# A change to a kernel

A Trainium2 kernel in Tile for eight cores. Each change is traced through the code before it is run; then its result is given, and at the end why.

## The inputs

From the reference program:

~~~python
kernel_name = 'mk_seq_postln_d1_jaxref_r4_a902ff'
_drawn_inputs = setup_float32
def setup_float32(seed: int=0):
    np.random.seed(seed)
    _w = jnp.asarray
    def _L0_attn_setup():
        import jax, jax.numpy as jnp
        import numpy as np
        DIM = 256
        N_HEADS = 16
        HEAD_DIM = DIM // N_HEADS
        SCALE = HEAD_DIM ** (-0.5)
        key = jax.random.key(0)
        k1, k2, k3 = jax.random.split(key, 3)
        x = jax.random.normal(k1, (4, 512, DIM), dtype=jnp.float32)
        w_qkv = jax.random.normal(k2, (DIM, 3 * DIM), dtype=jnp.float32) * DIM ** (-0.5)
        w_proj = jax.random.normal(k3, (DIM, DIM), dtype=jnp.float32) * DIM ** (-0.5)
        b_proj = jnp.zeros((DIM,), dtype=jnp.float32)
        return {'x': x, 'w_qkv': w_qkv, 'w_proj': w_proj, 'b_proj': b_proj}
    _L0_attn_in = _L0_attn_setup()
    def _L0_ffn_setup():
        import jax, jax.numpy as jnp
        import numpy as np
        B, C, D = (2, 512, 256)
        I = 512
        E, K = (8, 2)
        CF = 1.25
        key = jax.random.key(0)
        k1, k2, k3, k4 = jax.random.split(key, 4)
        scale = 0.02
        return {'hidden_states': jax.random.normal(k1, (B, C, D), jnp.float32), 'Wg': jax.random.normal(k2, (E, D), jnp.float32) * scale, 'W1': jax.random.normal(k3, (E, D, 2 * I), jnp.float32) * scale, 'W2': jax.random.normal(k4, (E, I, D), jnp.float32) * scale}
    _L0_ffn_in = _L0_ffn_setup()
    _d = {'L0_attn_x': _L0_attn_in['x'], 'L0_attn_w_qkv': _L0_attn_in['w_qkv'], 'L0_attn_w_proj': _L0_attn_in['w_proj'], 'L0_attn_b_proj': _L0_attn_in['b_proj'], 'L0_ffn_Wg': _L0_ffn_in['Wg'], 'L0_ffn_W1': _L0_ffn_in['W1'], 'L0_ffn_W2': _L0_ffn_in['W2']}
    _x0 = _d['L0_attn_x']
    _d['L0_attn_x'] = jax.random.normal(jax.random.fold_in(jax.random.key(0), 1), (32, 512, 256), dtype=_x0.dtype)
    del _x0
    return _d
def setup_float32(seed=0):
    import zlib
    import numpy as np
    out = dict(_drawn_inputs(seed))
    spreads = {'L0_attn_b_proj': (0.0, 0.1)}
    factors = {'L0_ffn_Wg': 3.652, 'L0_ffn_W1': 3.188, 'L0_ffn_W2': 3.181}
    for name, (base, spread) in spreads.items():
        noise = np.random.default_rng([zlib.crc32(name.encode()), seed]).standard_normal(out[name].shape)
        drawn = base * np.exp(spread * noise) if base else spread * noise
        out[name] = jnp.asarray(drawn.astype(out[name].dtype))
    for name, factor in factors.items():
        out[name] = (out[name] * factor).astype(out[name].dtype)
    return out
def setup_inputs():
    return {k: jnp.asarray(v).astype(jnp.bfloat16) for k, v in setup_float32(0).items()}
~~~

## The kernel

This version passes the check below.

~~~python
from concourse import mybir, bass
from concourse.bass import IndirectOffsetOnAxis
from concourse.ap import dram_disjoint_views
from concourse.libnrt import PhysicalAddress
from concourse.replica_groups import get_dma_mask_from_physical, logical_to_physical_core_id
BF = mybir.dt.bfloat16
F32 = mybir.dt.float32
I32 = mybir.dt.int32
U32 = mybir.dt.uint32
AF = mybir.ActivationFunctionType
ALU = mybir.AluOpType
AX = mybir.AxisListType
ET = mybir.EngineType
EPS = 1e-5
NB = 4
NT = 16
NU = 2
UOF = [0, 0, 0, 1]
UB0 = [UOF.index(u) for u in range(NU)]
UBL = [NB - 1 - UOF[::-1].index(u) for u in range(NU)]
UT0 = [4 * b for b in UB0]
UT = [4 * UOF.count(u) for u in range(NU)]
R = 128 * max(UT)
R1 = R + 128
NJ = [2 * n + 7 for n in UT]
NJM = max(NJ)
TRASH = 256 * max(UT)
W = 260
CAP = 5120
DEN_LO = 1e-24
DEN_HI = 1e33
HP = 400
SYNC = mybir.DependencyInfo(mybir.DependencyClass.Sync, mybir.DependencyReason.DATA)
NOSYNC = mybir.DependencyInfo(mybir.DependencyClass.NoSync, mybir.DependencyReason.DATA)
WHY = "the value is clamped or a count where it is made"
def input_shard_spec():
    return {"L0_attn_x": (("core_a", "core_b", "hbm"), None, None)}
def kernel(tc, ins, outs):
    nc = tc.nc
    x_d = ins["L0_attn_x"]
    wqkv_d = ins["L0_attn_w_qkv"]
    wp_d = ins["L0_attn_w_proj"]
    bp_d = ins["L0_attn_b_proj"]
    wg_d = ins["L0_ffn_Wg"]
    w1_d = ins["L0_ffn_W1"]
    w2_d = ins["L0_ffn_W2"]
    out = outs[0]
    from contextlib import ExitStack
    st = ExitStack()
    cp = st.enter_context(tc.sbuf_pool(name="const", bufs=1))
    ps = st.enter_context(tc.tile_pool(name="ps", bufs=1, space=bass.MemoryType.PSUM))
    dr = st.enter_context(tc.tile_pool(name="dr", bufs=1, space=bass.MemoryType.DRAM))
    def pm(shape, dt=F32):
        return ps.tile(shape, dt, tag="m", bufs=3, name="m")
    V, G, S, P = nc.vector, nc.gpsimd, nc.scalar, nc.tensor
    ident = cp.tile([128, 128], BF, name="ident")
    G.memset(ident[:], 0.0)
    G.affine_select(out=ident[:], in_=ident[:], compare_op=ALU.not_equal, fill=1.0, base=0,
                    pattern=[[-1, 128]], channel_multiplier=1)
    x_sb = [cp.tile([128, 4, 256], BF, name=f"x_sb{b}") for b in range(NB)]
    def load_x(b):
        nc.sync.dma_start(out=x_sb[b][:], in_=x_d[b].rearrange("(t p) d -> p t d", p=128))
    load_x(0)
    wq_raw = cp.tile([128, 2, 768], BF, name="wq_raw")
    nc.scalar.dma_start(out=wq_raw[:], in_=wqkv_d.rearrange("(c p) f -> p c f", p=128))
    for b in range(1, NB):
        load_x(b)
    wp_pad = cp.tile([128, 4, 264], BF, name="wp_pad")
    G.memset(wp_pad[:], 0.0)
    wp_v = wp_d.rearrange("(m q a p r) d -> p q r m a d", m=2, q=2, a=2, p=2)
    wg_raw = cp.tile([8, 256], BF, name="wg_raw")
    brow = cp.tile([1, 8], BF, name="brow")
    bias = cp.tile([128, 256], BF, name="bias")
    bT = cp.tile([128, 2], BF, name="bT")
    for j in range(4):
        for m in range(2):
            nc.sync.dma_start(out=wp_pad[32 * j:32 * j + 16, 2 * m:2 * m + 2, 0:256], in_=wp_v[j // 2][j % 2][:, m])
    nc.sync.dma_start(out=wg_raw[:], in_=wg_d[:, :])
    nc.sync.dma_start(out=bias[:], in_=bp_d[:].unsqueeze(0).to_broadcast([128, 256]))
    nc.sync.dma_start(out=bT[:], in_=bp_d.rearrange("(c p) -> p c", p=128))
    hrow = cp.tile([128, 4], F32, name="hrow")
    for a in range(4):
        V.tensor_reduce(hrow[:, a:a + 1], ident[:].rearrange("p (j a r) -> p j a r", a=4, r=16)[:, :, a, :],
                        axis=AX.XY, op=ALU.add)
    v_aug = [cp.tile([128, 4, 16, 32], BF, name=f"v_aug{b}") for b in range(2)]
    for b in range(2):
        G.memset(v_aug[b][:], 1.0)
    upper = cp.tile([128, 128], BF, name="upper")
    G.memset(upper[:], 0.0)
    G.affine_select(out=upper[:], in_=upper[:], compare_op=ALU.is_ge, fill=1.0, base=0,
                    pattern=[[-1, 128]], channel_multiplier=1)
    ones = cp.tile([128, 128], BF, name="ones")
    V.memset(ones[:], 1.0)
    it = cp.tile([128, 8], I32, name="it")
    G.iota(it[:], pattern=[[-1, 8]], base=8, channel_multiplier=0)
    w8 = cp.tile([128, 8], F32, name="w8")
    V.tensor_copy(w8[:], it[:])
    i8 = cp.tile([128, 8], F32, name="i8")
    V.tensor_scalar(i8[:], w8[:], -1.0, 8.0, op0=ALU.mult, op1=ALU.add)
    er = cp.tile([128, 8], F32, name="er")
    V.tensor_scalar(er[:], i8[:], float(R1), None, op0=ALU.mult)
    negh = cp.tile([128, 4], F32, name="negh")
    V.memset(negh[:], -0.5)
    itj = cp.tile([128, NJM], I32, name="itj")
    G.iota(itj[:], pattern=[[1, NJM]], base=0, channel_multiplier=0)
    jt = cp.tile([128, NJM], F32, name="jt")
    V.tensor_copy(jt[:], itj[:])
    itr = cp.tile([128, 8, 8], I32, name="itr")
    G.iota(itr[:], pattern=[[1, 8], [-1, 8]], base=0, channel_multiplier=0)
    tri = cp.tile([128, 8, 8], F32, name="tri")
    V.tensor_scalar(tri[:], itr[:], 0.0, None, op0=ALU.is_gt)
    reset = cp.tile([128, 8, 5], F32, name="reset")
    V.memset(reset[:], 1.0)
    V.memset(reset[:, :, 0:1], 0.0)
    zero = cp.tile([128, 15, W], BF, name="zero")
    V.memset(zero[:], 0.0)
    V.tensor_scalar(zero[:, :, 257], jt[:, 0:15], 16.0, float(TRASH), op0=ALU.mult, op1=ALU.add)
    xf = cp.tile([128, NT, W // 2], F32, name="xf")
    x1 = xf[:].bitcast(BF)
    itt = cp.tile([128, NT], I32, name="itt")
    for u in range(NU):
        G.iota(itt[:, UT0[u]:UT0[u] + UT[u]], pattern=[[256, UT[u]]], base=0, channel_multiplier=2)
    V.tensor_copy(xf[:, :, 128], itt[:])
    mv = cp.tile([128, NT, 2], F32, name="mv")
    rstd = cp.tile([128, NT], F32, name="rstd")
    lraw = cp.tile([128, NT, 8], F32, name="lraw")
    den = cp.tile([128, NB, 4, 16], F32, name="den")
    oh = [cp.tile([128, NT, 8], F32, name=f"oh{k}") for k in range(2)]
    dl = cp.tile([128, NT], F32, name="dl")
    slot = cp.tile([128, NT, 8], F32, name="slot")
    tidx = cp.tile([128, NT, 8], U32, name="tidx")
    tval = cp.tile([128, NT, 8], F32, name="tval")
    gt = [cp.tile([128, NT], F32, name=f"gt{k}") for k in range(2)]
    cum = [cp.tile([128, 8, 5], F32, name=f"cum{b}") for b in range(NB)]
    cnt = [c[:, :, 4] for c in cum]
    wreg = [cp.tile([1, NJ[u]], I32, name=f"wreg{u}") for u in range(NU)]
    rreg = [cp.tile([1, NJ[u]], I32, name=f"rreg{u}") for u in range(NU)]
    ej = [cp.tile([128, NJ[u]], F32, name=f"ej{u}") for u in range(NU)]
    wall = cp.tile([128, 8, 3072], BF, name="wall")
    wallf = wall[:].rearrange("p e f -> p (e f)")
    xs_d = [dr.tile([8 * R1 + 7 * 128, W], BF, name=f"xs_d{u}") for u in range(NU)]
    yt_d = [dr.tile([TRASH + 16 * 15, 256], BF, name=f"yt_d{u}") for u in range(NU)]
    for u in range(NU):
        nc.sync.dma_start(out=xs_d[u][8 * R1:, :].rearrange("(i p) d -> p i d", p=128), in_=zero[:, 8:15, :])
    xviews = [dram_disjoint_views(xs_d[u], 8) for u in range(NU)]
    wgT = cp.tile([128, 2, 8], BF, name="wgT")
    swg = cp.tile([128, 8], F32, name="swg")
    def setup_proj():
        for c in range(2):
            t = pm([128, 8], BF)
            P.transpose(t[:], wg_raw[:, 128 * c:128 * c + 128], ident[0:8, 0:8])
            V.tensor_copy(wgT[:, c, :], t[:])
        yield 500
        for g in range(4):
            t = pm([128, 2, 128], BF)
            for c in range(2):
                P.transpose(t[:, c, :], wp_pad[:, g, 128 * c:128 * c + 128], ident[:])
            wpT = ap.tile([128, 2, 128], BF, name="wpT", bufs=2)
            V.tensor_copy(wpT[:], t[:])
            yield 500
            t2 = pm([128, 8])
            for c in range(2):
                P.matmul(t2[:], lhsT=wpT[:, c, :], rhs=wgT[:, c, :], start=c == 0, stop=c == 1)
            V.tensor_copy(wp_pad[:, g, 256:264], t2[:])
        yield 500
        t = pm([1, 8])
        for c in range(2):
            P.matmul(t[:], lhsT=bT[:, c:c + 1], rhs=wgT[:, c, :], start=c == 0, stop=c == 1)
        V.tensor_copy(brow[:], t[:])
        t = pm([128, 8])
        for c in range(2):
            P.matmul(t[:], lhsT=ones[:], rhs=wgT[:, c, :], start=c == 0, stop=c == 1)
        V.tensor_scalar(swg[:], t[:], -1.0, None, op0=ALU.mult)
        yield 200
    def clear_xs(u, tag):
        er_ = rp.tile([1, 8], I32, name="crow", bufs=1)
        V.tensor_copy(er_[:], cnt[UBL[u]][0:1])
        yield
        rr = nc.values_load_multi_w_load_instructions(er_[:], engines=[ET.SP], min_val=0, max_val=8 * R1 - 128,
                                                      skip_runtime_bounds_check_because=WHY)[1]
        for e, r in enumerate(rr):
            i = nc.sync.dma_start(out=xviews[u][e][bass.ds(r, 128), :], in_=zero[:, e, :])
            tc.declare_no_dep(i.ins, group=f"scatter{u}{tag}", reason="no assignment has a slot there")
    def weights():
        for e in range(8):
            for c in range(2):
                yield wall[:, e, 1024 * c:1024 * c + 1024], w1_d[e][128 * c:128 * c + 128, :]
            yield wall[:, e, 2048:3072].rearrange("p (c d) -> p c d", c=4), w2_d[e].rearrange("(c p) d -> p c d", p=128)
    weight_pieces = list(weights())
    def load_weights(n=1):
        for dst, src in [weight_pieces.pop(0) for _ in range(min(n, len(weight_pieces)))]:
            i = G.dma_start(out=dst, in_=src)
            if "qk" in T:
                tc.add_manual_dep(i.ins, T["qk"].ins.name, SYNC, reason="small transfers stay quick")
    T = {"guard": False, "here": 0, "credit": 0}
    def few(n, g):
        return g if T["guard"] else n
    def prep_items(b):
        def xt():
            xT = ap.tile([128, 2, 512], BF, name="xT", bufs=few(3, 1))
            T["xT", b] = xT
            for c in range(2):
                t = pm([128, 512], BF)
                for k in range(4):
                    P.transpose(t[:, 128 * k:128 * k + 128], x_sb[b][:, k, 128 * c:128 * c + 128], ident[:])
                (S.copy if b == 0 and c else V.tensor_copy)(xT[:, c, :], t[:])
                yield 512
        def v(k):
            xT = T["xT", b]
            t = pm([128, 2, 256])
            for s in range(2):
                for c in range(2):
                    P.matmul(t[:, s, :], lhsT=xT[:, c, 128 * (k + s):128 * (k + s) + 128], rhs=wq_raw[:, c, 512:768],
                             start=c == 0, stop=c == 1)
                    yield 256
            V.tensor_copy(v_aug[b % 2][:, k:k + 2, :, 0:16], t[:].rearrange("p s (h r) -> p s h r", r=16))
        def q(m):
            if m == 0:
                T["q", b] = ap.tile([128, 2, 512], BF, name="q", bufs=2)
            t = pm([128, 512])
            for c in range(2):
                P.matmul(t[:], lhsT=wq_raw[:, c, 128 * m:128 * m + 128], rhs=T["xT", b][:, c, :], start=c == 0, stop=c == 1)
                yield 512
            V.tensor_copy(T["q", b][:, m, :], t[:])
        def k(m):
            if m == 0:
                T["k", b] = ap.tile([128, 8, 512], BF, name="k", bufs=2)
            t = pm([128, 512])
            for c in range(2):
                P.matmul(t[:], lhsT=wq_raw[:, c, 256 + 128 * m:384 + 128 * m], rhs=T["xT", b][:, c, :], start=c == 0, stop=c == 1)
                yield 512
            kf = ap.tile([128, 512], BF, name="kf", bufs=few(2, 1))
            (S.copy if b == 0 and m == 0 else V.tensor_copy)(kf[:], t[:])
            for a in range(4):
                (G if a > 1 and b % 2 else V).tensor_scalar(T["k", b][:, 4 * m + a, :], kf[:], hrow[:, a:a + 1], None, op0=ALU.mult)
        return dict(x=xt(), q0=q(0), k0=k(0), v0=v(0), v2=v(2), q1=q(1), k1=k(1))
    def prep_order(d):
        return [d[k] for k in ("x", "q0", "k0", "v0", "v2", "q1", "k1")]
    queue = []
    dq = []
    def need(*key):
        while not T.get(key):
            assert dq, key
            small()
    def small(n=1):
        while dq and n > 0:
            try:
                next(dq[0])
                n -= 1
            except StopIteration:
                dq.pop(0)
    def pump(cols):
        T["credit"] = min(T["credit"] + cols, cols)
        while queue and T["credit"] > 0:
            try:
                T["credit"] -= next(queue[0])
            except StopIteration:
                queue.pop(0)
    def drain():
        run(*queue)
        queue.clear()
        T["credit"] = 0
    def run(*gens):
        for g in gens:
            for _ in g:
                pass
    def prep_guard(b):
        xT = T["xT", b]
        indcol = ap.tile([128, 1], F32, name="indcol")
        V.tensor_reduce(indcol[:], ident[:].rearrange("p (j r) -> p j r", r=32)[:, :, 16], axis=AX.X, op=ALU.add)
        pads = []
        for i in range(2):
            dst = ap.tile([128, 8, 512], BF, name="k", bufs=2)
            for g in range(4):
                m, a = g // 2, g % 2
                w = ap.tile([128, 2, 4, 32], BF, name="wpad", bufs=1)
                V.memset(w[:], 0.0)
                for c in range(2):
                    for j in range(4):
                        h = 256 * i + 128 * m + 64 * (j % 2) + 32 * a + 16 * (j // 2)
                        V.tensor_copy(w[:, c, j, 0:16], wq_raw[:, c, h:h + 16])
                t = pm([128, 512])
                for c in range(2):
                    P.matmul(t[:], lhsT=w[:, c].rearrange("p j r -> p (j r)"), rhs=xT[:, c, :], start=c == 0, stop=c == 1)
                if i == 0:
                    V.tensor_copy(dst[:, g, :], t[:])
                else:
                    V.tensor_scalar(dst[:, g, :], t[:], indcol[:], None, op0=ALU.add)
            pads.append(dst)
        qT, kT = pads
        for qt in range(4):
            mx = ap.tile([128, 16], F32, name="mx", bufs=1)
            for h in range(16):
                g, j = h // 4, h % 4
                t = pm([128, 512])
                P.matmul(t[:], lhsT=qT[32 * j:32 * j + 32, g, 128 * qt:128 * qt + 128],
                         rhs=kT[32 * j:32 * j + 32, g, :], start=True, stop=True)
                V.tensor_reduce(mx[:, h:h + 1], t[:], axis=AX.X, op=ALU.max)
            mm = ap.tile([128, 16, 32], BF, name="mm", bufs=1)
            V.memset(mm[:], 0.0)
            V.tensor_scalar(mm[:, :, 16], mx[:], -1.0, None, op0=ALU.mult)
            t = pm([128, 4, 128], BF)
            for g in range(4):
                P.transpose(t[:, g, :], mm[:, 4 * g:4 * g + 4, :].rearrange("p j r -> p (j r)"), ident[:])
            V.tensor_tensor(qT[:, 0:4, 128 * qt:128 * qt + 128], qT[:, 0:4, 128 * qt:128 * qt + 128], t[:], op=ALU.add)
        T["q", b], T["k", b] = qT, kT
    def attention(b, plan, guard=False):
        pend = None
        def av_step(g, kc, es):
            if kc == 0:
                T["av"] = ps.tile([128, 512], F32, tag="av", bufs=1, name="av")
            av = T["av"]
            for j in range(4):
                P.matmul(av[32 * j:32 * j + 32, :], lhsT=v_aug[b % 2][:, kc, 8 * (g // 2) + 4 * (j % 2) + 2 * (g % 2) + j // 2, :],
                         rhs=es[j // 2][:, j % 2, :], start=kc == 0, stop=kc == 3)
            if kc == 3:
                a = ap.tile([128, 512], F32, name="avs", bufs=few(5, 3))
                V.tensor_copy(a[:], av[:])
                if guard:
                    run(normalise(b, g, a))
                else:
                    dq.insert(T["here"], normalise(b, g, a))
                    T["here"] += 1
        def normalise(b, g, a):
            rt, rf = [ap.tile([128, 512], F32, name="rf", bufs=few(3, 1)) for _ in range(2)]
            V.transpose(rt[:], a[:])
            yield
            V.tensor_copy(den[:, b, g, :], rt[:].rearrange("p (c r) -> p c r", r=32)[:, :, 16])
            rc = ap.tile([128, 16], F32, name="rc", bufs=2)
            V.reciprocal(rc[:], rt[:].rearrange("p (c r) -> p c r", r=32)[:, :, 16])
            V.transpose(rf[:].rearrange("p (c r) -> p c r", r=32), rc[:].unsqueeze(2).to_broadcast([128, 16, 32]))
            yield
            oT = ap.tile([128, 512], BF, name="oT", bufs=few(6, 4))
            (G if b < 2 else V).tensor_tensor(oT[:], a[:], rf[:], op=ALU.mult)
            T["oT", b, g] = oT
            if not guard:
                T["here"] -= 1
            yield
        steps = [(g, kc) for g in range(4) for kc in range(4)]
        def scores(g, kc, pr):
            if True:
                sc = ps.tile([128, 2, 512], F32, tag="sc", bufs=2, name="sc")
                for jj in range(2):
                    if guard:
                        rows, gq, gk = slice(32 * (2 * pr + jj), 32 * (2 * pr + jj) + 32), g, g
                    else:
                        rows, gq, gk = slice(64 * jj, 64 * jj + 64), g // 2, 2 * g + pr
                    T["qk"] = P.matmul(sc[:, jj, :], lhsT=T["k", b][rows, gk, 128 * kc:128 * kc + 128],
                             rhs=T["q", b][rows, gq, :], start=True, stop=True)
                e = ap.tile([128, 2, 512], BF, name="e", bufs=few(6, 4))
                S.activation(e[:], sc[:], AF.Exp, scale=0.25)
            return e
        for s, (g, kc) in enumerate(steps):
            for w in plan.get(s, []):
                if callable(w):
                    w()
                else:
                    queue.append(w)
            e0 = scores(g, kc, 0)
            pump(440)
            small(5 if b == NB - 1 else 2)
            e1 = scores(g, kc, 1)
            if pend:
                av_step(*pend)
            load_weights()
            pend = (g, kc, [e0, e1])
            pump(400)
            small(3 if b == NB - 1 else 1)
            if plan.get("drain") == s:
                drain()
        av_step(*pend)
    def tail_items(b, tag=""):
        def residual():
            xb = ap.tile([128, 4, 256], F32, name="xb", bufs=1)
            G.tensor_tensor(xb[:], x_sb[b][:], bias[:].unsqueeze(1).to_broadcast([128, 4, 256]), op=ALU.add)
            T["xb", b] = xb
            yield 0
        def proj(k):
            n = 4 * b + k
            xT = T["xT", b]
            y = pm([128, 264])
            for g in range(4):
                P.matmul(y[:], lhsT=T["oT", b, g][:, 128 * k:128 * k + 128], rhs=wp_pad[:, g, :], start=g == 0, stop=False)
                yield 264
            P.matmul(y[:, 256:264], lhsT=ones[0:1, :], rhs=brow[:], start=False, stop=False)
            for c in range(2):
                P.matmul(y[:, 256:264], lhsT=xT[:, c, 128 * k:128 * k + 128], rhs=wgT[:, c, :], start=False, stop=c == 1)
            yield 100
            z = ap.tile([128, 256], F32, name="z1", bufs=4)
            T["z1", n] = z
            V.tensor_tensor(z[:], y[:, 0:256], T["xb", b][:, k, :], op=ALU.add)
            V.tensor_copy(lraw[:, n, :], y[:, 256:264])
            if k == 3:
                dq.append(post(b, tag))
        return [residual()] + [proj(k) for k in range(4)]
    def post(b, tag):
        sl = slice(4 * b, 4 * b + 4)
        bn = rp.tile([128, 4, 6], F32, name="bn", bufs=2)
        for k in range(4):
            V.bn_stats(bn[:, k, :], T["z1", 4 * b + k][:])
            if k % 2:
                yield
        for k in range(4):
            V.bn_aggr(mv[:, 4 * b + k, :], bn[:, k, :])
        ve = rp.tile([128, 4], F32, name="ve", bufs=2)
        V.tensor_scalar(ve[:], mv[:, sl, 1], EPS, None, op0=ALU.add)
        G.tensor_tensor(rstd[:, sl], ve[:], negh[:], op=ALU.pow)
        yield
        for n in range(4 * b, 4 * b + 4):
            V.scalar_tensor_tensor(lraw[:, n, :], swg[:], mv[:, n, 0:1], lraw[:, n, :], op0=ALU.mult, op1=ALU.add)
        yield
        for n in range(4 * b, 4 * b + 4):
            V.max(tval[:, n, :], lraw[:, n, :])
        for n in range(4 * b, 4 * b + 4):
            V.max_index(tidx[:, n, :], tval[:, n, :], lraw[:, n, :])
        yield
        r = route(b, tag)
        for _ in range(2):
            next(r)
            yield
        for n in range(4 * b, 4 * b + 4):
            (G if b < 2 else V).tensor_scalar(x1[:, n, 0:256], T["z1", n][:], mv[:, n, 0:1], rstd[:, n:n + 1],
                                                    op0=ALU.subtract, op1=ALU.mult)
            if n % 2:
                yield
        yield from r
        if b == UBL[UOF[b]]:
            yield from table(UOF[b], tag)
    def bc(a, n=4):
        return a.unsqueeze(2).to_broadcast([128, n, 8])
    def bce(a, n=4):
        return a.unsqueeze(1).to_broadcast([128, n, 8])
    def t8(name, n=4):
        return rp.tile([128, n, 8], F32, name=name, bufs=1)
    def tn(name, n=4):
        return rp.tile([128, n], F32, name=name, bufs=1)
    def route(b, tag):
        u, sl = UOF[b], slice(4 * b, 4 * b + 4)
        first = b == UB0[u]
        V.tensor_copy(cum[b][:, :, 0], er[:] if first else cnt[b - 1])
        idx = rp.tile([128, 4, 2], F32, name="idx", bufs=1)
        V.tensor_copy(idx[:], tidx[:, sl, 0:2])
        V.tensor_copy(xf[:, sl, 129], tidx[:, sl, 0])
        for k in range(2):
            V.tensor_tensor(oh[k][:, sl, :], bce(i8[:]), bc(idx[:, :, k]), op=ALU.is_equal)
        yield
        sel = rp.tile([128, 4, 8], BF, name="sel", bufs=1)
        V.tensor_tensor(sel[:], oh[0][:, sl, :], oh[1][:, sl, :], op=ALU.add)
        V.tensor_tensor(dl[:, sl], tval[:, sl, 1], tval[:, sl, 0], op=ALU.subtract)
        for _ in range({1: 12, 2: 7}.get(b, 3)):
            yield
        pre = pm([128, 2, 4, 8])
        P.matmul(pre[:, 0].rearrange("p t e -> p (t e)"), lhsT=upper[:], rhs=sel[:].rearrange("p t e -> p (t e)"), start=True, stop=True)
        P.matmul(pre[:, 1].rearrange("p t e -> p (t e)"), lhsT=ones[:], rhs=sel[:].rearrange("p t e -> p (t e)"), start=True, stop=True)
        yield
        c5 = rp.tile([128, 8, 5], F32, name="c5", bufs=1)
        V.tensor_copy(c5[:, :, 0], cum[b][:, :, 0])
        V.tensor_copy(c5[:, :, 1:5], pre[:, 1].rearrange("p t e -> p e t"))
        V.tensor_tensor_scan(cum[b][:].rearrange("p e t -> p (e t)"), reset[:].rearrange("p e t -> p (e t)"),
                             c5[:].rearrange("p e t -> p (e t)"), 0.0, op0=ALU.mult, op1=ALU.add)
        V.tensor_tensor(slot[:, sl, :], cum[b][:, :, 0:4].rearrange("p e t -> p t e"), pre[:, 0], op=ALU.add)
        yield
        slots = []
        ws = [t8(f"w{k}") for k in range(2)]
        sfs = [tn(f"sf{k}") for k in range(2)]
        for k in range(2):
            V.tensor_tensor(ws[k][:], slot[:, sl, :], oh[k][:, sl, :], op=ALU.mult)
        yield
        for k in range(2):
            V.tensor_reduce(sfs[k][:], ws[k][:], axis=AX.X, op=ALU.add)
        yield
        for k in range(2):
            si = rp.tile([128, 4], U32, name=f"si{k}", bufs=2)
            V.tensor_copy(si[:], sfs[k][:])
            slots.append(si)
        for n in range(4):
            for k in range(2):
                i = G.indirect_dma_start(out=xs_d[u][:, :], out_offset=IndirectOffsetOnAxis(ap=slots[k][:, n:n + 1], axis=0),
                                         in_=x1[:, 4 * b + n, :], in_offset=None)
                key = f"scatter{u}{tag}"
                tc.declare_no_dep(i.ins, group=key, reason="every assignment has a slot of its own")
                tc.add_to_no_dep_group(key, i.ins)
    def soft():
        V.tensor_tensor(dl[:], dl[:], rstd[:], op=ALU.mult)
        yield
        yield
        th = rp.tile([128, NT], F32, name="th", bufs=1)
        S.activation(th[:], dl[:], AF.Tanh, scale=-0.5)
        for _ in range(3):
            yield
        V.tensor_scalar(gt[0][:], th[:], 0.5, 0.5, op0=ALU.mult, op1=ALU.add)
        V.tensor_scalar(gt[1][:], th[:], -0.5, 0.5, op0=ALU.mult, op1=ALU.add)
    def table(u, tag=""):
        yield from clear_xs(u, tag)
        ti = rp.tile([128, 8], I32, name="ti", bufs=1)
        V.scalar_tensor_tensor(ti[:], cnt[UBL[u]], 127.0, er[:], op0=ALU.add, op1=ALU.subtract)
        V.tensor_scalar(ti[:], ti[:], 7, None, op0=ALU.arith_shift_right)
        tf = rp.tile([128, 8], F32, name="tf", bufs=1)
        V.tensor_copy(tf[:], ti[:])
        tcum = rp.tile([128, 8], F32, name="tcum", bufs=1)
        V.tensor_tensor_scan(tcum[:], ones[:, 0:8], tf[:], 0.0, op0=ALU.mult, op1=ALU.add)
        yield
        n = NJ[u]
        ge = rp.tile([128, NJM, 8], F32, name="ge", bufs=1)[:, 0:n, :]
        V.tensor_tensor(ge, tcum[:].unsqueeze(1).to_broadcast([128, n, 8]),
                        jt[:, 0:n].unsqueeze(2).to_broadcast([128, n, 8]), op=ALU.is_le)
        ef = rp.tile([1, NJM], F32, name="ef", bufs=1)[:, 0:n]
        V.tensor_reduce(ej[u][:], ge, axis=AX.X, op=ALU.add)
        yield
        V.tensor_copy(ef, ej[u][0:1, :])
        V.tensor_scalar(ej[u][:], ej[u][:], 7.0, None, op0=ALU.min)
        V.tensor_scalar(wreg[u][:], ej[u][0:1, :], 3072.0, None, op0=ALU.mult)
        V.tensor_tensor(ge[0:1], ge[0:1], tf[0:1, :].unsqueeze(1).to_broadcast([1, n, 8]), op=ALU.mult)
        yield
        bf = rp.tile([1, NJM], F32, name="bf", bufs=1)[:, 0:n]
        V.tensor_reduce(bf, ge[0:1], axis=AX.X, op=ALU.add)
        V.tensor_tensor(bf, jt[0:1, 0:n], bf, op=ALU.subtract)
        V.tensor_scalar(bf, bf, 128.0, None, op0=ALU.mult)
        yield
        V.scalar_tensor_tensor(bf, ef, float(R1), bf, op0=ALU.mult, op1=ALU.add)
        V.tensor_copy(rreg[u][:], bf)
        T["table", u] = True
        yield
    def regs(t, j0, n, eng, hi):
        return nc.values_load_multi_w_load_instructions(t[0:1, j0:j0 + n], engines=[eng], min_val=0, max_val=hi,
                                                        skip_runtime_bounds_check_because=WHY)[1]
    def moe_regs(u):
        pe, sp = [], []
        for j0 in range(0, NJ[u], 8):
            n = min(8, NJ[u] - j0)
            pe.extend(regs(wreg[u], j0, n, ET.PE, 7 * 3072))
            sp.extend(regs(rreg[u], j0, n, ET.SP, 8 * R1 + 6 * 128))
        return pe, sp
    def moe0(u, j, rg):
        xg = rp.tile([128, W // 2], F32, name="xg", bufs=16)
        nc.sync.dma_start(out=xg[:].bitcast(BF), in_=xs_d[u][bass.ds(rg[1][j], 128), :])
        T["xg", u, j] = xg
    def moe1a(u, j):
        xg = T.pop(("xg", u, j))
        xb = xg[:].bitcast(BF)
        t = pm([128, 2, 128], BF)
        for c in range(2):
            P.transpose(t[:, c, :], xb[:, 128 * c:128 * c + 128], ident[:])
        xgT = rp.tile([128, 2, 128], BF, name="xgT", bufs=4)
        S.copy(xgT[:], t[:])
        T["xgT", u, j] = xgT
        di = rp.tile([128, 1], U32, name="di", bufs=8)
        V.scalar_tensor_tensor(di[:], xg[:, 129:130], ej[u][:, j:j + 1], xg[:, 128:129], op0=ALU.not_equal, op1=ALU.add)
        T["di", u, j] = di
    def moe1b(u, j, rg):
        pe, xgT = rg[0], T["xgT", u, j]
        h = ps.tile([128, 2, 512], F32, tag="sc", bufs=2, name="h")
        for i in range(2):
            for c in range(2):
                P.matmul(h[:, i, :], lhsT=xgT[:, c, :], rhs=wallf[:, bass.ds(pe[j] + (c * 1024 + i * 512), 512)],
                         start=c == 0, stop=c == 1)
        gl = rp.tile([128, 512], BF, name="gl", bufs=2)
        S.activation(gl[:], h[:, 0, :], AF.Gelu)
        hm = rp.tile([128, 512], BF, name="hm", bufs=3)
        V.tensor_tensor(hm[:], gl[:], h[:, 1, :], op=ALU.mult)
        T["hm", u, j] = hm
    def moe2a(u, j):
        t = pm([128, 4, 128], BF)
        for c in range(4):
            P.transpose(t[:, c, :], T["hm", u, j][:, 128 * c:128 * c + 128], ident[:])
        hT = rp.tile([128, 4, 128], BF, name="hT", bufs=3)
        S.copy(hT[:], t[:])
        T["hT", u, j] = hT
    def moe2b(u, j, rg):
        pe, hT = rg[0], T["hT", u, j]
        y = pm([128, 256])
        for c in range(4):
            P.matmul(y[:], lhsT=hT[:, c, :], rhs=wallf[:, bass.ds(pe[j] + (2048 + c * 256), 256)],
                     start=c == 0, stop=c == 3)
        ysb = rp.tile([128, 256], BF, name="ysb", bufs=6)
        S.copy(ysb[:], y[:])
        i = G.indirect_dma_start(out=yt_d[u][:, :], out_offset=IndirectOffsetOnAxis(ap=T["di", u, j][:], axis=0),
                                 in_=ysb[:], in_offset=None)
        key = f"result{u}{T['guard']}"
        tc.declare_no_dep(i.ins, group=key, reason="every assignment has a row of its own; the spare rows are not read")
        tc.add_to_no_dep_group(key, i.ins)
    def pipeline(work, rg, at={}, rate=1):
        done = [0, 0]
        def ahead(k, n):
            while done[k] < min(n, len(work)):
                u, j = work[done[k]]
                if u not in rg:
                    break
                if k == 1:
                    moe1a(u, j)
                elif ("xg", u, j) not in T:
                    moe0(u, j, rg[u])
                done[k] += 1
        ahead(0, 5)
        ahead(1, 2)
        for i in range(len(work) + 2):
            for f in at.get(i, []):
                f()
            if i < len(work):
                ahead(0, i + (6 if work[i][0] < NU - 1 else 14))
                ahead(1, i + 2)
                moe1b(*work[i], rg[work[i][0]])
            small(rate)
            if 1 <= i <= len(work):
                moe2a(*work[i - 1])
            small(rate)
            if i >= 2:
                moe2b(*work[i - 2], rg[work[i - 2][0]])
    rp = st.enter_context(tc.sbuf_pool(name="rp", bufs=1))
    man = st.enter_context(tc.manual_schedule(engines={ET.PE, ET.SP, ET.DVE, ET.Activation, ET.Pool}))
    mp = st.enter_context(tc.sbuf_pool(name="mp", bufs=1))
    ax = ExitStack()
    ap = ax.enter_context(tc.sbuf_pool(name="ap", bufs=1))
    pr = [prep_items(b) for b in range(NB)]
    tails = [tail_items(b) for b in range(NB)]
    rg = {}
    def names(b, *keys):
        return [pr[b][k] for k in keys]
    def front(*gens):
        return lambda: queue.__setitem__(slice(0, 0), list(gens))
    def plan(**kw):
        return {int(k[1:]) if k[0] == "w" else k: v for k, v in kw.items()}
    def settle(b):
        run(*prep_order(pr[b]))
    def rg0():
        need("table", 0)
        rg[0] = moe_regs(0)
    run(*names(0, "x", "q0", "k0"))
    attention(0, plan(w0=names(0, "v0", "v2"), drain=0, w1=names(0, "q1", "k1"), w3=[setup_proj()],
                      w6=list(prep_order(pr[1]))))
    settle(1)
    attention(1, plan(w0=prep_order(pr[2]), w1=[front(tails[0][0])], w4=[front(*tails[0][1:])]))
    settle(2)
    attention(2, plan(w0=prep_order(pr[3]), w1=[front(tails[1][0])], w4=[front(*tails[1][1:])]))
    settle(3)
    attention(3, plan(w0=[front(tails[2][0])], w2=[front(*tails[2][1:])], w11=[tails[3][0]], w15=[rg0, lambda: [moe0(0, j, rg[0]) for j in range(5)]]))
    bad = cp.tile([128, 1], BF, name="bad")
    def in_range():
        b1 = rp.tile([128, 2], F32, name="b1")
        dall = den[:].rearrange("p b g f -> p (b g f)")
        V.tensor_reduce(b1[:, 0:1], dall, axis=AX.X, op=ALU.max)
        V.tensor_reduce(b1[:, 1:2], dall, axis=AX.X, op=ALU.min)
        yield
        b2 = rp.tile([128, 2], F32, name="b2")
        V.tensor_scalar(b2[:, 0:1], b1[:, 0:1], DEN_HI, None, op0=ALU.is_gt)
        V.tensor_scalar(b2[:, 1:2], b1[:, 1:2], DEN_LO, None, op0=ALU.is_lt)
        V.tensor_tensor(bad[:], b2[:, 0:1], b2[:, 1:2], op=ALU.add)
        yield
        yield
        yield
        yield
        fp = pm([128, 1])
        P.matmul(fp[:], lhsT=ones[:], rhs=bad[:], start=True, stop=True)
        yield
        V.tensor_copy(ctot[:, 8:9], fp[:])
    call = mp.tile([128, 8, 9], F32, name="call")
    ctot = mp.tile([128, 9], F32, name="ctot")
    prev = mp.tile([128, NU, 8], F32, name="prev")
    def exchange():
        V.tensor_tensor(ctot[:, 0:8], cnt[UBL[0]], cnt[UBL[1]], op=ALU.add)
        with tc.collective(replica_groups=[list(range(8))], shared_outs=[call[:]], sems=1) as cc:
            (recv,) = cc.sems
            inc = cc.remote_dma_broadcast_einops(call[:], ctot[:], remote_sem=recv, repeat="R p f -> S p R f")
            cc.wait_inc(recv, inc, acquire=[call[:]])
        for _ in range(8):
            yield
        pid = V.partition_id()
        lower = mp.tile([128, 8, 8], F32, name="lower")
        V.scalar_tensor_tensor(call[:, :, 0:8], er[:].unsqueeze(1).to_broadcast([128, 8, 8]), -2.0, call[:, :, 0:8],
                               op0=ALU.mult, op1=ALU.add)
        V.tensor_tensor(lower[:], call[:, :, 0:8].rearrange("p r e -> p e r"),
                        tri[:, bass.ds(pid, 1), :].to_broadcast([128, 8, 8]), op=ALU.mult)
        V.tensor_reduce(prev[:, 0, :], lower[:], axis=AX.X, op=ALU.add)
        V.tensor_tensor(prev[:, 0, :], prev[:, 0, :], er[:], op=ALU.subtract)
        V.tensor_tensor(prev[:, 1, :], prev[:, 0, :], cnt[UBL[0]], op=ALU.add)
        V.tensor_tensor(prev[:, 1, :], prev[:, 1, :], er[:], op=ALU.subtract)
        yield
    def gates(u):
        sl = slice(UT0[u], UT0[u] + UT[u])
        kp = mp.tile([128, max(UT), 8], F32, name="kp", bufs=1)[:, 0:UT[u], :]
        V.tensor_tensor(kp, slot[:, sl, :], bce(prev[:, u, :], UT[u]), op=ALU.add)
        V.tensor_scalar(kp, kp, float(CAP), None, op0=ALU.is_lt)
        for k in range(2):
            w = mp.tile([128, max(UT), 8], F32, name="gw", bufs=1)[:, 0:UT[u], :]
            V.tensor_tensor(w, kp, oh[k][:, sl, :], op=ALU.mult)
            sf = mp.tile([128, max(UT)], F32, name="gsf", bufs=2)[:, 0:UT[u]]
            V.tensor_reduce(sf, w, axis=AX.X, op=ALU.add)
            V.tensor_tensor(gt[k][:, sl], gt[k][:, sl], sf, op=ALU.mult)
            yield
    fin = mp.tile([128, NT, 256], BF, name="fin")
    def gather(u, n0, w, eng=nc.sync):
        r = ep.tile([128, 4, 2, 256], BF, name="r", bufs=3)
        eng.dma_start(out=r[:, 0:w], in_=yt_d[u][256 * n0:256 * (n0 + w), :].rearrange("(n p k) d -> p n k d", p=128, k=2))
        for i in range(w):
            T["r", u, n0 + i] = r[:, i]
    def ship(cc, ev, pieces, eng, dma):
        t0 = pieces[0][0]
        outv = out.rearrange("(r b) (t p) d -> p (b t) r d", b=4, p=128)
        for arm in tc.SwitchCoreId(eng, n=256):
            r, base = arm.logical % 8, arm.logical - arm.logical % 8
            phys = [logical_to_physical_core_id(base + i, arm.node_id_4) for i in range(8)]
            to = PhysicalAddress.from_phys(phys[0], node_id=arm.node_id_4)
            masks = [0] + [get_dma_mask_from_physical(phys[i], phys[0]) for i in range(1, 8)]
            assert phys[r] == arm.pa.phys
            if r == 0:
                cc.wait_entry_barrier(synchronizes=[ev[:]])
            for t, w, sem in pieces:
                if r:
                    cc.remote_dma(ev[:, r, t - t0:t - t0 + w, :].rearrange("p t d -> p (t d)"),
                                  fin[:, t:t + w, :].rearrange("p t d -> p (t d)"), remote_sem=sem,
                                  pid=to.pnc, routing_id=to.rid, dma_engine_mask=masks[r])
                else:
                    dma(out=outv[:, t:t + w, 0, :], in_=fin[:, t:t + w, :])
                    cc.wait_inc(sem, sum(bin(m).count("1") for m in masks), acquire=[ev[:, :, t - t0:t - t0 + w, :]])
                    for i in range(w):
                        dma(out=outv[:, t + i, 1:8, :], in_=ev[:, 1:8, t - t0 + i, :])
    def rg1():
        need("table", 1)
        rg[1] = moe_regs(1)
    def later():
        yield from in_range()
        yield from soft()
        yield from exchange()
        for u in range(NU):
            yield from gates(u)
        T["gates",] = True
    def tail3():
        need("oT", 3, 3)
        run(*tails[3][1:])
        dq.append(later())
    ex = ExitStack()
    ep = None
    def ship_first(q):
        ev = T["ev"][q]
        with tc.collective(replica_groups=[list(range(8))], shared_outs=[ev[:]], sems=2, stream=f"first{q}") as cc:
            ship(cc, ev, [(4 * q + 2 * i, 2, cc.sems[i]) for i in range(2)], [ET.Pool, ET.SP], nc.sync.dma_start)
    def ship_again(q):
        ev = ep.tile([128, 8, 1024], BF, name="ev", bufs=2)
        with tc.collective(replica_groups=[list(range(8))], shared_outs=[ev[:]], sems=1) as cc:
            (recv,) = cc.sems
            inc = cc.remote_dma_broadcast_einops(ev[:], fin[:, 4 * q:4 * q + 4, :].rearrange("p t d -> p (t d)"),
                                                 remote_sem=recv, repeat="R p f -> S p R f")
            cc.wait_inc(recv, inc, acquire=[ev[:]])
        for r in range(8):
            nc.sync.dma_start(out=out[4 * r + q].rearrange("(t p) d -> p t d", p=128),
                              in_=ev[:, r, :].rearrange("p (t d) -> p t d", t=4))
    def first_part():
        nonlocal ep
        need("gates")
        ax.close()
        ep = ex.enter_context(tc.sbuf_pool(name="ep", bufs=1))
        T["ev"] = [ep.tile([128, 8, 4, 256], BF, name=f"ev{i}") for i in range(UT[0] // 4)]
        for n0 in range(0, UT[0], 4):
            gather(0, n0, 4)
    gf = mp.tile([1, 1], F32, name="gf")
    fi = mp.tile([1, 1], I32, name="fi")
    def out_of_range():
        V.tensor_reduce(gf[:], call[0:1, :, 8], axis=AX.X, op=ALU.add)
        V.tensor_copy(fi[:], gf[:])
    C = {}
    warm = mp.tile([128, 1], F32, name="warm")
    def sums(u, i, w=4):
        q, k = (u, i // w), i % w
        if k == 0:
            C[q] = mp.tile([128, 4, 2], F32, name="mv2", bufs=4)[:, 0:w, :], []
        m, zs = C[q]
        r, n = T["r", u, i], UT0[u] + i
        z = ep.tile([128, 256], F32, name="z", bufs=10)
        V.scalar_tensor_tensor(z[:], r[:, 0], gt[0][:, n:n + 1], x1[:, n, 0:256], op0=ALU.mult, op1=ALU.add)
        V.scalar_tensor_tensor(z[:], r[:, 1], gt[1][:, n:n + 1], z[:], op0=ALU.mult, op1=ALU.add)
        bn = mp.tile([128, 6], F32, name="bn2", bufs=4)
        V.bn_stats(bn[:], z[:])
        V.bn_aggr(m[:, k, :], bn[:])
        zs.append(z)
        if k == w - 1:
            rr2 = mp.tile([128, 4], F32, name="rr2", bufs=4)[:, 0:w]
            V.tensor_scalar(rr2, m[:, :, 1], EPS, None, op0=ALU.add)
            C[q] += (rr2,)
    def last_sums(q):
        ii = [2 * q, 2 * q + 1]
        zs = [ep.tile([128, 256], F32, name="z", bufs=10) for _ in ii]
        m = mp.tile([128, 4, 2], F32, name="mv2", bufs=4)[:, 0:2, :]
        rr2 = mp.tile([128, 4], F32, name="rr2", bufs=4)[:, 0:2]
        bn = [mp.tile([128, 6], F32, name="bn2", bufs=4) for _ in ii]
        for k, i in enumerate(ii):
            n = UT0[1] + i
            V.scalar_tensor_tensor(zs[k][:], T["r", 1, i][:, 0], gt[0][:, n:n + 1], x1[:, n, 0:256], op0=ALU.mult, op1=ALU.add)
        for k, i in enumerate(ii):
            n = UT0[1] + i
            V.scalar_tensor_tensor(zs[k][:], T["r", 1, i][:, 1], gt[1][:, n:n + 1], zs[k][:], op0=ALU.mult, op1=ALU.add)
        yield
        for k in range(2):
            V.bn_stats(bn[k][:], zs[k][:])
        for k in range(2):
            V.bn_aggr(m[:, k, :], bn[k][:])
        V.tensor_scalar(rr2, m[:, :, 1], EPS, None, op0=ALU.add)
        C[1, q] = (m, zs, rr2)
    def scale(u, q):
        rr2 = C[u, q][2]
        G.tensor_tensor(rr2, rr2, negh[:, 0:len(C[u, q][1])], op=ALU.pow)
    def offset(u, q):
        m, _, rr2 = C[u, q]
        nm = mp.tile([128, 4], F32, name="nm", bufs=4)[:, 0:len(C[u, q][1])]
        V.scalar_tensor_tensor(nm, m[:, :, 0], -1.0, rr2, op0=ALU.mult, op1=ALU.mult)
        C[u, q] += (nm,)
    def norm(u, q, eng):
        m, zs, rr2 = C[u, q][:3]
        for k in range(len(zs)):
            o = fin[:, UT0[u] + len(zs) * q + k, :]
            if eng is S:
                S.activation(o, zs[k][:], AF.Identity, scale=rr2[:, k:k + 1], bias=C[u, q][3][:, k:k + 1])
            else:
                eng.tensor_scalar(o, zs[k][:], m[:, k, 0:1], rr2[:, k:k + 1], op0=ALU.subtract, op1=ALU.mult)
    drain()
    work = [(u, j) for u in range(NU) for j in range(NJ[u])]
    n = NJ[0]
    at = {}
    def on(i, f, *a):
        at.setdefault(i, []).append(lambda: f(*a))
    on(4, tail3)
    on(n - 6, rg1)
    on(n + 2, first_part)
    on(n + 3, out_of_range)
    for i in range(UT[0]):
        on(n + 5 + (i // 2 if i < 4 else i - 2), sums, 0, i)
    for q in range(3):
        on(n + 6 + 4 * q, scale, 0, q)
        on(n + 7 + 4 * q, offset, 0, q)
        on(n + 8 + 4 * q, norm, 0, q, S)
        if q < 2:
            on(n + 8 + 4 * q, ship_first, q)
    pipeline(work, rg, at)
    small(1 << 20)
    ship_first(2)
    for k in range(0, UT[1], 2):
        gather(1, k, 2, nc.gpsimd)
    S.activation(warm[:], negh[:, 0:1], AF.Sqrt, scale=-1.0)
    a, b2 = last_sums(0), last_sums(1)
    run(a)
    S.activation(C[1, 0][2], C[1, 0][2], AF.Sqrt)
    next(b2)
    V.reciprocal(C[1, 0][2], C[1, 0][2])
    offset(1, 0)
    norm(1, 0, S)
    run(b2)
    S.activation(C[1, 1][2], C[1, 1][2], AF.Sqrt)
    V.reciprocal(C[1, 1][2], C[1, 1][2])
    norm(1, 1, V)
    ev = T["ev"][0]
    with tc.collective(replica_groups=[list(range(8))], shared_outs=[ev[:]], sems=UT[1], stream="second") as cc:
        ship(cc, ev, [(UT0[1] + i, 1, cc.sems[i]) for i in range(UT[1])], [ET.Pool, ET.SP], nc.sync.dma_start)
    ex.close()
    _, (flag,) = nc.values_load_multi_w_load_instructions(fi[:], min_val=0, max_val=1024, skip_runtime_bounds_check_because=WHY)
    with tc.If(flag > 0):
        T["guard"] = True
        with tc.sbuf_pool(name="apx", bufs=1) as ap:
            for b in range(NB):
                d = prep_items(b)
                run(d["x"], d["v0"], d["v2"])
                prep_guard(b)
                attention(b, {}, True)
                run(*tail_items(b, "x"))
                small(1 << 20)
        rgx = {u: moe_regs(u) for u in range(NU)}
        pipeline(work, rgx)
        run(soft(), exchange())
        for u in range(NU):
            run(gates(u))
        with tc.sbuf_pool(name="ey", bufs=1) as ep:
            for u in range(NU):
                for k in range(0, UT[u], 4):
                    gather(u, k, 4)
                    for i in range(k, k + 4):
                        sums(u, i)
                    scale(u, k // 4)
                    norm(u, k // 4, V)
            for q in range(NB):
                ship_again(q)
    st.close()
~~~

## The check

Each version is built for the chip and then run in the instruction-level simulator with its race detector on. The run must end, and the outputs must be finite and agree with the reference within bounds. A version can fail by a data race, a semaphore race, a deadlock, NaN or inf, wrong values, a read of memory that it has not written, or a refusal by the build. The simulator fills memory that was never written with NaN and refuses most reads of bytes that still belong to an earlier tile. Tile gives a tile its slot at its first write; tiles of one tag take their slots in the order in which the code first writes them, while other ready work may be reordered; a deadlock over slots is found when the kernel is built. The race detector takes semaphore waits and drains, with what follows from them, as order. Queue order serves between TensorE's matmuls and transposes, except in the row-tile case below; on another engine it does not order a compute instruction's write after an earlier compute instruction's read, whatever the distance. It also counts as data races, when nothing orders them, two engines on one PSUM bank and 32-partition quadrant, reads included; two matmuls from different row tiles of one tiling mode into one bank and quadrant; and two Pool instructions in which different Q7 cores both read or both write the same 16 partitions, the cores being counted from each operand's start partition. A wait on an engine's compute instruction covers its earlier compute instructions. Most reads of SBUF or PSUM bytes last written under another tensor's name are refused, padding included.

## Change 1, to the kernel above

~~~diff
--- before.py
+++ after.py
@@ -776,21 +776,27 @@
             rr2 = mp.tile([128, 4], F32, name="rr2", bufs=4)[:, 0:w]
             V.tensor_scalar(rr2, m[:, :, 1], EPS, None, op0=ALU.add)
             C[q] += (rr2,)
+    def diagonals():
+        for i in range(UT[1]):
+            n = UT0[1] + i
+            T["dg", i] = ep.tile([128, 2, 128], BF, name="dg", bufs=UT[1])
+            for k in range(2):
+                V.tensor_scalar(T["dg", i][:, k, :], ident[:], gt[k][:, n:n + 1], None, op0=ALU.mult)
     def last_sums(q):
         ii = [2 * q, 2 * q + 1]
-        zs = [ep.tile([128, 256], F32, name="z", bufs=10) for _ in ii]
+        zp = ps.tile([128, 2, 512], F32, tag="sc", bufs=2, name="zp")
+        zs = [zp[:, k, 0:256] for k in range(2)]
         m = mp.tile([128, 4, 2], F32, name="mv2", bufs=4)[:, 0:2, :]
         rr2 = mp.tile([128, 4], F32, name="rr2", bufs=4)[:, 0:2]
         bn = [mp.tile([128, 6], F32, name="bn2", bufs=4) for _ in ii]
-        for k, i in enumerate(ii):
-            n = UT0[1] + i
-            V.scalar_tensor_tensor(zs[k][:], T["r", 1, i][:, 0], gt[0][:, n:n + 1], x1[:, n, 0:256], op0=ALU.mult, op1=ALU.add)
-        for k, i in enumerate(ii):
-            n = UT0[1] + i
-            V.scalar_tensor_tensor(zs[k][:], T["r", 1, i][:, 1], gt[1][:, n:n + 1], zs[k][:], op0=ALU.mult, op1=ALU.add)
-        yield
+        for z, i in zip(zs, ii):
+            P.matmul(z, lhsT=ident[:], rhs=x1[:, UT0[1] + i, 0:256], start=True, stop=False)
+        for z, i in zip(zs, ii):
+            for k in range(2):
+                P.matmul(z, lhsT=T["dg", i][:, k, :], rhs=T["r", 1, i][:, k], start=False, stop=k == 1)
         for k in range(2):
             V.bn_stats(bn[k][:], zs[k][:])
+        yield
         for k in range(2):
             V.bn_aggr(m[:, k, :], bn[k][:])
         V.tensor_scalar(rr2, m[:, :, 1], EPS, None, op0=ALU.add)
@@ -826,11 +832,12 @@
     for q in range(3):
         on(n + 6 + 4 * q, scale, 0, q)
         on(n + 7 + 4 * q, offset, 0, q)
-        on(n + 8 + 4 * q, norm, 0, q, S)
+        on(n + 8 + 4 * q, norm, 0, q, S if q < 2 else V)
         if q < 2:
             on(n + 8 + 4 * q, ship_first, q)
     pipeline(work, rg, at)
     small(1 << 20)
+    diagonals()
     ship_first(2)
     for k in range(0, UT[1], 2):
         gather(1, k, 2, nc.gpsimd)
~~~

### Trace

1. Hunks in order.
   - `diagonals()` is new. It makes four `dg` tiles `[128, 2, 128]` BF in pool `ep`, and V fills them from `ident` and `gt[k][:, n:n+1]`, n = 12..15.
   - `last_sums` takes a PSUM tile `zp` `[128, 2, 512]` F32 under tag `sc` (bufs=2) instead of two `z` tiles. Six matmuls replace four V instructions, and the `yield` moves to after `bn_stats`.
   - `norm(0, 2, ...)` goes from S to V.
   - `diagonals()` is called between `small(1 << 20)` and `ship_first(2)`.

2. Constants: UT = [12, 4], UT0 = [0, 12], NJ = [31, 15], n = 31. `work` has 46 items, so the pipeline index runs 0..47. `norm` for q = 2 is hung at n + 8 + 8 = 39 + 8 = 47, the last trip, and does run.

3. Does `diagonals` find a live pool and final gates? `ep` is a variable of `kernel`; `first_part` sets it at index 33 through `nonlocal ep`, and `ex.close()` comes after the last use. `first_part` begins with `need("gates")`, and `T["gates",] = True` is set only after `gates(1)` was emitted. So `gt[k][:, 12:16]` already has its last write, the multiply by `sf`, by V. The bytes are read under their own name, and `ident` is never rewritten.

4. Is `V.tensor_scalar(T["dg", i][:, k, :], ident[:], gt[k][:, n:n + 1], None, op0=ALU.mult)` legal? The input is bf16 SBUF, the pointer scalar is fp32 `[128, 1]` and the output is bf16. The Trainium skill on VectorE lets a [P, 1] scalar have its own dtype. All operands start at partition 0, so no quadrant differs. Both halves of each `dg` tile are written before a matmul reads them.

5. Space: `dg` adds 4 × 512 = 2048 B. `ep` then has `ev` 3 × 16384 = 49152, `r` 3 × 4096 = 12288, `z` 10 × 1024 = 10240 and `dg` 2048, together 73728 B. Under it lie `cp` (about 95.7 KB, of which `wall` 49152, `xf` 8320, `x_sb` 8192, `v_aug` 8192, `zero` 7808), `rp` about 24.7 KB and `mp` about 10.4 KB, close to 130800 B. The sum is about 204500 B against about 208 KiB. Some 8 KB remain; it fits.

6. PSUM geometry: `zp` is 4096 B per partition. `zs[0]` lies at byte 0 (the tile's first bank) and `zs[1]` at byte 2048 (its second), each 256 fp32 wide. No new tag arises; `sc` keeps two slots of the same shape, so PSUM use is unchanged.

7. Accumulation. Issue order: ident into z0 (start), ident into z1 (start), then dg0 and dg1 into z0, dg0 and dg1 into z1. Two groups are open at once: does the second `start=True` wipe the first's bits? As the Trainium skill on PSUM says, clearing covers the bank holding the output and the written quadrants. The groups sit in different banks, so z0's bits survive. `start=False` adds, giving x1 + g0·r0 + g1·r1.

8. Mathematics: `lhsT=dg` is diagonal, so its transpose is itself and row p gets gt[p]·r[p]. The contraction now spans all partitions, so a NaN in any row of `r` would spoil a whole column through 0 × NaN. Are all rows of `r` written? `yt_d[1]` rows 0..1023 are 4 × 128 tokens × 2. Every assignment has a slot in `xs_d` and its own result row; capacity enters only as a zero gate, so dropped rows are still computed and finite. The spare rows start at TRASH = 3072, outside the gather's 256·n0 range. The suspicion closes.

9. Precision: gates are rounded to bf16, at most about 0.4 % of each term, with exact products summed in fp32. `x1` and `r` were bf16 already, and the identity passes `x1` unchanged. A layer norm and a bf16 output follow. This is far below a wrong-value fault.

10. Slots of `sc`: the last two users are `h` of work items 44 and 45, read by S (Gelu) and V (`hm`). `run(a)` writes zp0 in the slot of item 44, and `next(b2)` writes zp1 in that of 45. Both earlier readers come before in program order and depend on nothing later. zp0 is last read by `norm(1, 0, S)`, zp1 by `norm(1, 1, V)`; no third `sc` tile is needed until the guarded branch. No cycle arises.

11. Readers of `zp`. `bn_stats` by V reads PSUM after the last matmul. `norm(1, 0, S)` later reads the same banks on ScalarE. Could V and S meet there, reads included? S needs `rr2` and `nm`, which come from `bn_aggr`, after `bn_stats`; the semaphore chain V → S (Sqrt) → V (reciprocal, offset) → S orders it. While S reads zp0, PE and V work on zp1, other banks. For zp1 only PE then V touch it.

12. Shapes in the consumers: `zs[k][:]` now indexes an access pattern of `[128, 256]`, just as `rr2` and `kp` are indexed access patterns. `offset` and `norm` use `len(zs)` = 2. ScalarE and VectorE may read fp32 PSUM. `scale` is not called with u = 1 outside the guarded branch.

13. Yield move: `run(a)` finishes all. `next(b2)` now emits matmuls and `bn_stats`, and `run(b2)` the aggregates; `m`, `rr2` and `C[1, 1]` exist before the Sqrt uses them. The four `bn2` tiles fit bufs=4.

14. `r` slots: gathers (1,0) and (1,2) reuse the first two of three slots, whose readers are V's `sums(0, 0..7)`, earlier. The new reader is PE, and Tile's wait for the DMA attaches to the matmuls.

15. `norm(0, 2, V)`: V reads `m` and `rr2` after Pool's pow at `scale` (index 45) and writes `fin[:, 8:12]`. `ship_first(2)` comes after in code and reads `fin` through tracked accesses. `offset(0, 2)` still writes `nm`, now unread by anyone, which harms nothing. V's queue holds norm, then `diagonals`, neither waiting on Pool's ship, so no cycle forms with Pool's gathers.

16. Weighing: the riskiest new access is ScalarE's read of zp0's banks after VectorE's `bn_stats`; `V.tensor_scalar(rr2, m[:, :, 1], EPS, ...)` with the Sqrt and reciprocal after it closes it. Nothing found fails; the forecast is a pass.

Verdict before the run: it passes the check (chance of passing: 86 in 100).

### Result

The version passed the check.

## Why change 1 passed

A near version deadlocked:

~~~text
concourse.bass_interp.DeadlockException: Deadlock detected!
Tile m_6442 (needed by I-6448, InstMatmult from kernel.py::792) is waiting for a slot of tag 'm' (without tag= or offset=, a tile's tag is its name) of pool 'ps' (bufs=3); all of that tag's slots are held by m_6423, m_6424, m_6441.
If the tiles on a line above must be live at the same time, raise bufs= for their tag or give some of them another tag.
Core 0, ins I-6449, InstMatmult from kernel.py::795 deadlocked waiting for instruction I-6448, InstMatmult from kernel.py::792 to start in instruction I-6449
[cut]
~~~

From that version to this one:

~~~diff
--- before.py
+++ after.py
@@ -785,13 +785,14 @@
     def last_sums(q):
         ii = [2 * q, 2 * q + 1]
-        zs = [pm([128, 256]) for _ in ii]
+        zp = ps.tile([128, 2, 512], F32, tag="sc", bufs=2, name="zp")
+        zs = [zp[:, k, 0:256] for k in range(2)]
         m = mp.tile([128, 4, 2], F32, name="mv2", bufs=4)[:, 0:2, :]
         rr2 = mp.tile([128, 4], F32, name="rr2", bufs=4)[:, 0:2]
         bn = [mp.tile([128, 6], F32, name="bn2", bufs=4) for _ in ii]
         for z, i in zip(zs, ii):
-            P.matmul(z[:], lhsT=ident[:], rhs=x1[:, UT0[1] + i, 0:256], start=True, stop=False)
+            P.matmul(z, lhsT=ident[:], rhs=x1[:, UT0[1] + i, 0:256], start=True, stop=False)
         for z, i in zip(zs, ii):
             for k in range(2):
-                P.matmul(z[:], lhsT=T["dg", i][:, k, :], rhs=T["r", 1, i][:, k], start=False, stop=k == 1)
+                P.matmul(z, lhsT=T["dg", i][:, k, :], rhs=T["r", 1, i][:, k], start=False, stop=k == 1)
         for k in range(2):
             V.bn_stats(bn[k][:], zs[k][:])
~~~

The easiest place to break is PSUM slots. In program order `next(b2)` stands before `offset(1, 0)` and `norm(1, 0, S)`, so the sums of both `last_sums` calls are live at once: four `[128, 256]` results.

The near version took each from `pm`, tag `m`, bufs=3. The message says that `m_6442`, needed by matmul I-6448, waits while `m_6423`, `m_6424` and `m_6441` hold every slot. By the code and the consecutive numbers these are the two sums of `a` and the first of `b2`. The first two go free only after `norm(1, 0, S)` reads them. That needs `V.reciprocal` and `offset`, which follow the `bn_stats` of `b2` on V, whose order `manual_schedule` fixes. That `bn_stats` needs the matmul that lacks a slot, so the cycle closes; I-6449, the next matmul, queues behind I-6448.

Now `zp = ps.tile([128, 2, 512], F32, tag="sc", bufs=2, name="zp")` holds a pair in one tile. Two calls need exactly the two `sc` slots. Their earlier owners, the last `h` tiles, are read by Gelu and the `hm` product, which wait for nothing later. The rule is from the message: tiles live together need that many slots.

The two sums of a tile lie in separate 2 KiB banks, so by the Trainium skill on PSUM neither `start=True` clears the other's bits.

On a chip. No chip run of this version is shown, and a pass in the simulator leaves that open.

The trace in hindsight. The forecast was right. Step 10 decided it: zp0 and zp1 take the slots of the last two `h` tiles and no third `sc` tile is needed before the guarded branch. Step 7 closed the accumulation risk by separate banks.

Step 11 is false in "While S reads zp0, PE and V work on zp1", as regards both PE and V: the zp1 matmuls feed the `bn_stats` of `b2`, which precedes `V.reciprocal` and `offset(1, 0)` on V, and `norm(1, 0, S)` needs those, so PE and that `bn_stats` have finished with zp1 by then. V next reads zp1 in `norm(1, 1, V)`, which waits for the second Sqrt, queued on S behind `norm(1, 0, S)`; meanwhile V works only on SBUF statistics. The ordering conclusion stands.

The pass settles the space total that step 5 gave only approximately and, for the simulator, the bf16 gates of step 9 and the finite rows of step 8.

To carry over. When results move into a PSUM tag, count the tiles live together across interleaved generators, and check whether the last reader that frees a slot, or anything it waits for, sits, on a fixed-order engine, behind work that needs that slot.
